# A change to a kernel

A Trainium2 kernel in raw Bass. Each change is traced through the code before it is run; then its result is given, and at the end why.

## The inputs

The reference program's inputs, by name, type and shape:

~~~text
L0_attn_x: float32 [4, 1024, 256]
L0_attn_Wq: float32 [256, 256]
L0_attn_Wk: float32 [256, 256]
L0_attn_Wv: float32 [256, 256]
L0_attn_Wf1: float32 [256, 32]
L0_attn_Wf2: float32 [32, 256]
L0_attn_Wbeta: float32 [256, 8]
L0_attn_Wog1: float32 [256, 32]
L0_attn_Wog2: float32 [32, 256]
L0_attn_norm_w: float32 [256]
L0_attn_Wo: float32 [256, 256]
L0_ffn_w1: float32 [8, 1024, 256]
L0_ffn_w2: float32 [8, 256, 512]
L0_ffn_router_w: float32 [8, 256]
~~~

## The kernel

This version passes the check below. Parts that the changes do not touch are left out, as marked.

~~~python
import numpy as np
from contextlib import ExitStack
from dataclasses import dataclass
import concourse.bass as bass
from concourse import mybir
F32 = mybir.dt.float32
I32 = mybir.dt.int32
U32 = mybir.dt.uint32
ALU = mybir.AluOpType
ACT = mybir.ActivationFunctionType
AX = mybir.AxisListType
P = 128
BATCH, SEQ, DIM = 4, 1024, 256
TOKENS = BATCH * SEQ
KCH = DIM // P
EXPERTS, INNER, TOPK = 8, 512, 2
# ... lines 17 to 19 left out
SLOTS = TOKENS * TOPK // P + EXPERTS - 1
PAIRS = SLOTS // 2
assert SLOTS == 2 * PAIRS + 1
SPARE_TILES = EXPERTS - 1
# ... lines 24 to 26 left out
XS_SPARE = EXPERTS * ROOM
XS_ROWS = XS_SPARE + SPARE_TILES * P
XW = DIM + 4
SUM_ROWS = TOKENS + P
GROUPS = 4
GT = TOKENS // P // GROUPS
LEAD, CHOSEN = 2, GROUPS - 1
HEADS, HD = 8, 32
HQ = P // HD
CHAINS = (HEADS // HQ) * BATCH
RANK = 32
EPS = 1e-6
CT = 16
SUB = 2 * CT
UN = 16
PT = CT * UN
PASSES = SEQ // PT
GS = CT + 1
# ... lines 45 to 51 left out
HS = 33 * SUB
FG = 2 * RANK + HEADS
def clear(nc, sems):
# ... lines 55 to 58 left out
    with nc.Block() as block:
        @block.sync
        def _(sp):
            for x in runs[0::3]:
                sp.sem_clear(x)
        @block.scalar
        def _(act):
            for x in runs[1::3]:
                act.sem_clear(x)
        @block.vector
        def _(dve):
            for x in runs[2::3]:
                dve.sem_clear(x)
def ffn_constants():
    c = {}
# ... lines 74 to 79 stand in the diff
        e, e * ROOM,
        np.arange(TOKENS // P) * P, np.arange(SLOTS),
    ]).astype(np.float32)
    c["row"] = np.repeat(row[None, :], P, 0)
# ... lines 84 to 90 stand in the diff
    link(dve.scalar_tensor_tensor(out=root[:, :], in0=tmp[:, :], scalar=1.5, in1=root[:, :], op0=ALU.add, op1=ALU.mult))
class Counting:
    def __init__(self, lasting, s_own):
        self.ones, self.row, self.s_own, self.links = lasting["ones"], lasting["row"], s_own, 0
        k = 64
        self.LT = self.row[:, 0:k]
        self.EXPERT, self.FIRST = (self.row[:, k + EXPERTS * i:k + EXPERTS * (i + 1)] for i in range(2))
# ... lines 98 to 103 left out
class Routing(Counting):
    def __init__(self, table, lasting, sb, sem, banks, rw, ident, rows, slot_u):
        super().__init__(lasting, sem("r_own"))
        self.rw, self.ident, self.lower = rw, ident, lasting["lower"]
        self.next, self.token = table.next, table.token
        self.rows, self.slot_u = rows, slot_u
        self.stats, self.xt = sb("stats", [P, GT, 6]), [sb(f"xt{i}", [P, KCH, P]) for i in range(2)]
# ... lines 111 to 115 left out
        self.sel, self.upto = sb("sel", [P, TOPK, GT, EXPERTS]), sb("upto", [P, EXPERTS, GT])
        self.slot_f, self.wtop = sb("slot_f", [P, TOPK, GT]), sb("wtop", [P, TOPK, GT])
        self.p_t, self.p_g, self.p_c = banks
# ... lines 119 to 132 stand in the diff
        return dve.tensor_copy(table.next[:, :], lasting["row"][:, 64 + EXPERTS:64 + 2 * EXPERTS])
    def stats_vector(self, dve, x, i):
        dve.bn_stats(self.stats[:, i, :], x[:, i, :]).then_inc(self.s_stat, 1)
    def moments_vector(self, dve, g):
# ... lines 137 to 139 left out
        dve.wait_ge(r.s_stat, GT * (g + 1))
# ... lines 141 to 186 left out
    def rank_vector(self, dve, g):
# ... lines 188 to 200 left out
        dve.tensor_scalar(r.both[:, :, :], r.rank[:, :, :], float(TOPK), None, ALU.is_lt).then_inc(r.s_both, 1)
# ... lines 202 to 230 left out
        before = r.p_c[g][0].rearrange("p (i e) -> p i e", e=EXPERTS)
# ... lines 232 to 252 left out
    def turn_scalar(self, act, g, std=None):
        r = self
        for i in range(GT):
# ... lines 256 to 261 left out
            act.copy(r.xt[n % 2][:, :, :].rearrange("p k t -> p (k t)"), r.p_t[n % 2][:, 0:DIM]).then_inc(r.s_xt, 1)
# ... lines 263 to 297 left out
    def late_turn_scalar(self, act, g, q):
# ... lines 299 to 301 left out
        for i in range(2):
            act.copy(r.xt[i][:, :, :].rearrange("p k t -> p (k t)"), r.late[:, i * DIM:(i + 1) * DIM]).then_inc(r.s_xt, 1)
# ... lines 304 to 310 left out
    def count_tensor(self, pe, g):
# ... lines 312 to 316 left out
        pe.matmul(r.p_c[g][0], r.lower[:, :], flat, start=True, stop=True).then_inc(r.s_cnt, 1)
        pe.matmul(r.p_c[g][1], r.ones[:, :], flat, start=True, stop=True).then_inc(r.s_cnt, 1)
# ... lines 319 to 322 left out
class Table:
# ... lines 324 to 335 left out
    def empty(self, pool, rows, part):
# ... lines 337 to 382 left out
    def rest_entries_vector(self, dve, r):
# ... lines 384 to 387 left out
        dve.tensor_copy(t.expert[:, t.full:SLOTS], t.tab_f[0:1, t.full:SLOTS]).then_inc(t.s_tab, 1)
        rest = t.tile_f[0:1, t.full:SLOTS]
        link(dve.tensor_scalar(rest, rest, t.used[0:1, 0:1], float(t.full), ALU.add, ALU.subtract))
        dve.tensor_copy(t.tile[:, t.full:SLOTS], rest).then_inc(t.s_tab, 1)
    def tail_rows(self, sp, e, empty, xs, s):
# ... lines 393 to 395 left out
        row = sp.value_load(self.tail[0:1, e:e + 1], min_val=0, max_val=XS_SPARE - P)
        sp.dma_start(xs[bass.ds(row, P), :], empty[:, :]).then_inc(s, 16)
def spare_rows(eng, empty, xs, s):
    for m in range(SPARE_TILES):
        eng.dma_start(xs[XS_SPARE + m * P:XS_SPARE + (m + 1) * P, :], empty[:, :]).then_inc(s, 16)
def ffn_first(nc, tag, x_in, x1, a, xs, pool_sems):
    with ExitStack() as ctx:
        sems = []
        def sb(name, shape, dt=F32):
            return ctx.enter_context(nc.sbuf_tensor(f"{tag}_{name}", shape, dt))
        def sem(name):
# ... lines 407 to 420 stand in the diff
        r = Routing(table, lasting, sb, sem, (psum[0:2], p_g, p_c), rw, ident, [sb(f"rows{i}", [P, GT, XW]) for i in range(GROUPS)],
                    [sb(f"slot_u{i}", [P, TOPK, GT], U32) for i in range(GROUPS)])
        def first_sync(sp):
            for g in range(GROUPS):
# ... lines 425 to 433 stand in the diff
                    sp.dma_start(token_rows(x1, b * SEQ + g * PT, PT // P), x[g][:, 2 * b:2 * b + 2, :]).then_inc(s_copy, 16)
            sp.wait_ge(table.s_zero, 2)
            spare_rows(sp, empty, xs, s_init)
            wts.load(sp, a, range(READY))
            sp.wait_ge(s_copy, 16 * BATCH * LEAD)
        def next_sync(sp, load):
            for m in range(2, AHEAD + 2):
                load(m, m % 2)
            wts.load(sp, a, range(READY, EXPERTS))
        def first_vector(dve):
            for g in range(CHOSEN + 1):
                dve.wait_ge(s_x[g], 16 * BATCH)
                for i in range(GT):
                    r.stats_vector(dve, x[g], i)
                r.moments_vector(dve, g)
# ... lines 449 to 455 stand in the diff
                    r.choose_vector(dve, g - 1)
                if g == LEAD:
                    table.full_vector(dve, r)
        def first_scalar(act):
            act.preload_act_table_set("natural_log_exp_and_others")
            r.std_scalar(act, 0)
            for g in range(CHOSEN + 1):
                if g > 0:
                    r.choose_scalar(act, g - 1)
                if g < CHOSEN:
# ... lines 466 to 479 stand in the diff
                scatter(pool, r.rows[g], r.slot_u[g], xs, pool_sems["scat"])
            pool.wait_ge(s_copy, 16 * BATCH * GROUPS)
# ... lines 482 to 488 stand in the diff
def ffn_second(nc, tag, a, table, x2, out, xs, pool_sems):
    with ExitStack() as ctx:
        sems = []
        def sb(name, shape, dt=F32):
            return ctx.enter_context(nc.sbuf_tensor(f"{tag}_{name}", shape, dt))
        def sem(name):
# ... lines 495 to 525 stand in the diff
            for g in range(GROUPS):
                rows = slice(g * TOKENS // GROUPS, (g + 1) * TOKENS // GROUPS)
                sp.dma_start(out[rows, :].rearrange("(p i) d -> p (i d)", p=P),
                             x2[rows, :].rearrange("(p i) d -> p (i d)", p=P)).then_inc(s_copy, 16)
# ... lines 530 to 536 stand in the diff
        clear(nc, sems)
def late_gate(psum):
    return psum[7][:, 0:GT * EXPERTS]
def late_counts(psum):
    return psum[7][:, P:P + GT * EXPERTS], psum[7][:, 2 * P:2 * P + GT * EXPERTS]
@dataclass
class Front:
# ... lines 544 to 550 left out
class Late:
    r: object
    g: int
    x: object
    s_x: object
    s_cst: object
    constants: int
    s_init: object
    spares: int
    empty: object
    scattered: int
    groups: list
    slots: object
# ... lines 564 to 573 left out
class Weights:
# ... lines 575 to 577 left out
    def load(self, sp, a, which):
        for e in which:
            if e > 0:
                sp.wait_ge(self.s, 32 * e)
            sp.dma_start(self.w1[:, e * 2048:(e + 1) * 2048].rearrange("p (k f) -> p k f", k=KCH), a["w1t"][e]).then_inc(self.s, 16)
            sp.dma_start(self.w2[:, e * 1024:(e + 1) * 1024].rearrange("p (k f) -> p k f", k=ICH), a["w2t"][e]).then_inc(self.s, 16)
def token_rows(t, first, count):
    return t[first:first + count * P, :].rearrange("(i p) d -> p i d", p=P)
def experts(nc, sb, sem, psum, a, ident, table, wts, xs, total, pool_sems, first_of, late, rows_ahead, finish=None):
# ... lines 587 to 600 left out
    r.late = psum[1]
# ... lines 602 to 615 left out
    def fetch(eng, copy, m, b, half):
        e = eng.value_load(table.expert[0:1, bass.ds(m, 1)], min_val=0, max_val=EXPERTS - 1)
        eng.wait_ge(wts.s, e * 32 + 32)
        src = w1[:, :].rearrange("p (e k s f) -> p e k s f", e=EXPERTS, k=KCH, s=2)[:, bass.ds(e, 1), :, half, :]
        copy(half_now[half][b][:, :, :], src.rearrange("p e k f -> p (e k) f")).then_inc(s_now[half], 1)
    with nc.Block() as block:
        @block.sync
        def _(sp):
            def load(m, b):
                if not early(m, ahead):
                    sp.wait_ge(s_xT, m - 1)
                    sp.wait_ge(s_wt, m - 1)
                t = sp.value_load(table.tile[0:1, bass.ds(m, 1)], min_val=0, max_val=XS_SPARE // P + SPARE_TILES - 1)
                sp.dma_start(tile(m, b), xs[bass.ds(t * P, P), :]).then_inc(s_ahead[m] if early(m, ahead - 2) else s_in[b], 16)
            first_of.sync(sp)
            sp.wait_ge(table.s_tab, 2)
            sp.wait_ge(pool_sems["scat"], late.scattered)
# ... lines 633 to 642 left out
            sp.wait_ge(late.s_init, 16 * (late.spares + EXPERTS))
            sp.wait_ge(pool_sems["late"], gathered)
# ... lines 645 to 654 left out
        def _(pe):
# ... lines 656 to 720 left out
        def _(act):
# ... lines 722 to 732 left out
            def step(m, b, last=False):
# ... lines 734 to 736 left out
                act.copy(rowsT[b][:, :], p_x).then_inc(s_xTs, 1)
# ... lines 738 to 759 left out
        def _(dve):
            def meta(m, j, b):
                arrived(dve, m, j, b)
                row = tile(m, b)
                if not early(m):
                    dve.wait_ge(s_ys, m - 1)
                dve.tensor_tensor(first[b][:, :], row[:, DIM + 3:DIM + 4], table.tab_f[:, bass.ds(m, 1)], ALU.is_equal).then_inc(s_first, 1)
                dve.tensor_copy(place_f[b][:, :], row[:, DIM:DIM + 1]).then_inc(s_place, 1)
# ... lines 768 to 788 left out
            def route(m):
                if m == at.stats:
                    dve.wait_ge(late.s_x, 16 * BATCH)
                    dve.wait_ge(late.s_cst, late.constants)
# ... lines 793 to 834 left out
        def _(pool):
            def step(m, j, b):
                pool.wait_ge(s_ys, m + 1)
                if not (isinstance(m, int) and m == 0):
                    pool.wait_ge(s_out[1 - b], 16 * j if b == 0 else 16 * j + 16)
                pool.sem_inc(s_go, 1)
                pool.indirect_dma_start(total, bass.IndirectOffsetOnAxis(ap=place[b][:, 0:1], axis=0), yout[b][:, :], None,
                                        compute_op=ALU.add).then_inc(s_out[b], 16)
            def route(m, n, at):
                if m == at:
                    pool.wait_ge(r.s_rows, n + 1)
                if at <= m < at + GT:
                    b = n % len(r.rows)
                    scatter(pool, r.rows[b], r.slot_u[b], xs, pool_sems["late"], range(m - at, m - at + 1))
            first_of.gpsimd(pool)
            last = (at.scatters + GT + 1) // 2
            for m in range(2 * last):
                for n in late.groups[:-1]:
                    route(m, n, 0)
                route(m, g, at.scatters)
                step(m, m // 2, m % 2)
            with pool.Fori(last, PAIRS) as j:
                for b in range(2):
                    step(2 * j + b, j, b)
            step(SLOTS - 1, PAIRS, 0)
            for b in range(2):
                pool.wait_ge(s_out[b], 16 * (PAIRS + 1 - b))
# ... lines 862 to 878 stand in the diff
        def last(name, shape, dt=F32):
            return ctx.enter_context(nc.sbuf_tensor(f"at_{name}", shape, dt))
        kept = []
        psum = [ctx.enter_context(nc.psum_tensor(f"at_bank{i}", [P, 512], F32)) for i in range(2)]
        wide = ctx.enter_context(nc.psum_tensor("at_wide", [P, 1024], F32))
        psum += [wide[:, 0:512], wide[:, 512:1024]]
        psum += [ctx.enter_context(nc.psum_tensor(f"at_bank{i}", [P, 512], F32)) for i in range(4, 8)]
        wq, wk, wv, wo = (last(n, [P, KCH, DIM]) for n in ("wq", "wk", "wv", "wo"))
# ... lines 887 to 896 stand in the diff
        eg, ek = last("eg", [P, CHAINS, UN * GS]), last("ek", [P, CHAINS, UN * GS])
        lf = ek
        fg = last("fg", [FG, BATCH * PT])
        kept_rows, kept_slots = last("kept_rows", [P, GT, XW]), last("kept_slots", [P, TOPK, GT], U32)
# ... lines 901 to 945 stand in the diff
            def sb(name, shape, dt=F32, at=scope):
                return at.enter_context(nc.sbuf_tensor(f"{tag}_{name}", shape, dt))
            def sem(name):
                sems.append(scope.enter_context(nc.semaphore(f"{tag}_{name}")))
                return sems[-1]
            return scope, sb, sem, sems
        def routing(sb, sem, banks):
            return Routing(table, lasting, sb, sem, banks, rw, ident, [kept_rows], [kept_slots])
        def fetched(sem):
            b = dict.fromkeys(("o", "xr", "xa", "ya", "stats"))
            b.update({n: sem(n) for n in ("pre", "nxt")})
# ... lines 957 to 960 left out
                b["xa"], b["ya"] = (sb(n, [P, BATCH * PT // P, DIM], at=z) for n in ("xa", "ya"))
                b["stats"] = sb("stats", [P, BATCH * PT // P, 6], at=z)
        def one(tag, s, nxt):
            scope, sb, sem, sems = emission(tag)
            with scope:
                b = fetched(sem)
                decays_and_triangles(nc, sb, sem, psum, s, env, nxt is None)
                with ExitStack() as z:
                    rows(sb, z, b, nxt is not None)
                    scan(nc, sb, sem, psum, s, env, b, nxt)
                    between(nc, sb, sem, psum, s, nxt, env, b, routing)
# ... lines 972 to 978 stand in the diff
            one("pass", s, s + 1)
        one("end", PASSES - 1, None)
        clear(nc, kept)
# ... lines 982 to 988 stand in the diff
    ends, begins = prev is not None, nxt is not None
    routes = ends and begins
    NT = BATCH * PT // P
    JOBS = [(t, w, g, c) for t, w in ((k, wk), (q, wq)) for g, c in QUARTERS]
    SQUARES = [psum[i] for i in (3, 2, 0, 1)]
    def rows(t, n, b, first=0):
        return t[bass.ds(first + b * SEQ + n * PT, PT), :].rearrange("(i p) d -> p i d", p=P)
    with ExitStack() as scope:
        def tb(name, shape, dt=F32):
# ... lines 998 to 1006 left out
        s_y, s_sqy, s_ssy, s_ly, s_ry, s_yn, s_wo, s_out = (sem("y" + n) for n in ("y", "sq", "ss", "l", "r", "n", "wo", "out"))
# ... lines 1008 to 1010 left out
        if routes:
            small = [psum[3][:, i * P:i * P + GT * EXPERTS] for i in (0, 2, 3)]
            r = routing(lambda n, sh, dt=F32: sb("r_" + n, sh, dt, at=scope), sem, (psum[0:2], small[0:1], [(small[1], small[2])]))
        with nc.Block() as block:
# ... lines 1015 to 1020 stand in the diff
                        sp.dma_start(rows(x2, prev, b), xr[:, 2 * b:2 * b + 2, :]).then_inc(s_st, 16)
                        stores += 16
                if stores:
                    sp.wait_ge(s_st, stores)
            @block.gpsimd
            def _(pool):
                if ends:
                    for j, (g, c) in enumerate(QUARTERS):
                        pool.wait_ge(s_y, j + 1)
                        if j >= 2:
                            pool.wait_ge(s_ssy, j - 1)
                        pool.tensor_tensor(sqy[j % 2][:, :], both(o, g, c), both(o, g, c), ALU.mult).then_inc(s_sqy, 1)
                if begins:
                    for j, (g, c) in enumerate(QUARTERS):
                        pool.wait_ge(s_ev, j + 1)
                        pool.tensor_tensor(sqk[j][:, :], both(k, g, c), both(k, g, c), ALU.mult).then_inc(s_sq, 1)
            @block.tensor
            def _(pe):
                def job(j):
                    t, w, g, c = JOBS[j]
                    if j >= 3:
                        pe.wait_ge(s_ev, j - 2)
                    for kc in range(KCH):
# ... lines 1044 to 1049 stand in the diff
                        pe.matmul(psum[4 + j][:, :], headsum[:, :], sqy[j % 2][:, :], start=True, stop=True).then_inc(s_ssy, 1)
                    for i in range(2 * j, 2 * j + 2) if begins else ():
                        pe.wait_ge(s_xn, i + 1)
                        if i >= 2:
                            pe.wait_ge(s_xt, i - 1)
                        for c in range(KCH):
                            t = pe.transpose(psum[i % 2][:, c * P:(c + 1) * P], xn[:, i, c * P:(c + 1) * P], ident[:, :])
                        t.then_inc(s_tr, 1)
                if ends:
                    pe.wait_ge(s_yn, 4)
                    for i in range(NT):
                        b, half = i // 2, i % 2
                        if i >= 2:
                            pe.wait_ge(s_out, i - 1)
                        for g in range(2):
                            t = pe.matmul(psum[2 + i % 2][:, 0:DIM], o[:, g * BATCH + b, half * P:(half + 1) * P], wo[:, g, :], start=(g == 0), stop=(g == 1))
# ... lines 1066 to 1071 stand in the diff
                                          start=(kc == 0), stop=(kc == KCH - 1))
                        t.then_inc(s_fg, 1)
                    pe.wait_ge(s_fgc, 2)
                    for j, (g, c) in enumerate(QUARTERS):
                        if ends:
                            pe.wait_ge(s_ly, j + 1)
                        pe.matmul(psum[4 + j][:, :], wrank[0:RANK, g * P:(g + 1) * P], fg[0:RANK, c * 512:(c + 1) * 512],
# ... lines 1079 to 1086 left out
                if begins:
                    for j in range(4, 8):
                        job(j)
                    for j in range(4):
# ... lines 1091 to 1094 left out
                        pe.matmul(SQUARES[j][:, :], headsum[:, :], sqk[j][:, :], start=True, stop=True).then_inc(s_ss, 1)
# ... lines 1096 to 1100 left out
            @block.scalar
            def _(act):
                def job(j):
                    t, w, g, c = JOBS[j]
                    act.wait_ge(s_mm, j + 1)
                    act.activation(both(t, g, c), psum[j % 3][:, :], ACT.Silu).then_inc(s_ev, 1)
                def turn(i):
# ... lines 1108 to 1113 stand in the diff
                    act.wait_ge(s_lv, 1)
                    act.activation(rstd[:, :], rstd[:, :], ACT.Exp, scale=-0.5).then_inc(s_std, 1)
                for j in range(4):
                    if ends:
# ... lines 1118 to 1120 left out
                        act.activation(ry[j % 2][:, :], psum[4 + j][:, :], ACT.Ln, bias=eps4[:, 0:1], scale=1.0 / HD).then_inc(s_ly, 1)
# ... lines 1122 to 1130 left out
                if begins:
                    act.wait_ge(s_fg, 1)
                    act.copy(fg[:, 0:512], psum[0][0:FG, :]).then_inc(s_fgc, 1)
                if routes:
                    r.std_scalar(act, 0)
                if begins:
                    act.wait_ge(s_fg, 2)
                    act.copy(fg[:, 512:1024], psum[1][0:FG, :]).then_inc(s_fgc, 1)
# ... lines 1139 to 1149 left out
                if begins:
# ... lines 1151 to 1157 left out
                    act.activation(fg[2 * RANK:FG, :], fg[2 * RANK:FG, :], ACT.Tanh, scale=0.5).then_inc(s_bt, 1)
# ... lines 1159 to 1161 left out
                    for first in (0, 2):
                        two = range(first, first + 2)
                        for j in two:
# ... lines 1165 to 1167 left out
                            act.activation(rn[j % 2][:, :], SQUARES[j][:, :], ACT.Ln, bias=epsk[:, 0:1]).then_inc(s_n1, 1)
# ... lines 1169 to 1172 left out
            def _(dve):
# ... lines 1174 to 1178 left out
                def log_f(j):
                    g, c = QUARTERS[j]
                    dve.wait_ge(s_l, j + 1)
                    dve.scalar_tensor_tensor(
# ... lines 1183 to 1188 stand in the diff
                    dve.tensor_tensor(dm[:, :], stats[:, :, 1], stats[:, :, 4], ALU.subtract)
                    link(dve.tensor_tensor(var[:, :], stats[:, :, 2], stats[:, :, 5], ALU.add))
                    dve.tensor_tensor(dm[:, :], dm[:, :], dm[:, :], ALU.mult)
# ... lines 1192 to 1208 left out
                if ends:
                    for i in range(NT + 1):
                        if i < NT:
                            dve.wait_ge(s_wo, i + 1)
                            dve.tensor_tensor(xr[:, i, :], xr[:, i, :], psum[2 + i % 2][:, 0:DIM], ALU.add).then_inc(s_out, 1)
# ... lines 1214 to 1224 left out
                if begins:
                    dve.wait_ge(s_bt, 1)
                    dve.tensor_scalar(fg[2 * RANK:FG, :], fg[2 * RANK:FG, :], 1.0, None, ALU.add).then_inc(s_beta, 1)
                    for j, (g, c) in enumerate(QUARTERS):
                        dve.wait_ge(s_n2, j + 1)
                        dve.tensor_tensor(both(k, g, c), both(k, g, c), rn[j % 2][:, :], ALU.mult).then_inc(s_kn, 1)
# ... lines 1231 to 1236 stand in the diff
    HALVES = CHAINS // 2
    with ExitStack() as outer:
        a_sb = sb("a_sb", [P, CHAINS * UN, PAIR * RW], at=outer)
# ... lines 1240 to 1249 left out
        with ExitStack() as scope:
# ... lines 1251 to 1259 left out
            kf, late = tb("kf", [P, PT]), tb("late", [P, 2, PT // 2])
            prod = [tb(f"prod{i}", [P, UN * FE]) for i in range(2)]
            if last:
                env["table"].room(tb, sem)
                counting = Counting(env["lasting"], sem("own"))
# ... lines 1265 to 1271 left out
            s_kf, s_lt, s_pr = sem("kf"), sem("late"), sem("pr")
# ... lines 1273 to 1292 left out
            with nc.Block() as block:
                @block.vector
                def _(dve):
                    def decay(n):
                        b, c = n % 2, chain(n)
                        if n < 2:
                            dve.tensor_copy(pmask[b], mask[:, 0:HG]).then_inc(s_pm, 1)
# ... lines 1300 to 1307 left out
                    def differences(n):
# ... lines 1309 to 1316 left out
                        dve.tensor_tensor(ek[:, c, :].rearrange("p (u s) -> p u s", s=GS),
                                          gs[b][:, :, CT:GS].to_broadcast([P, UN, GS]), gx[b], ALU.subtract).then_inc(s_d, 1)
# ... lines 1319 to 1352 left out
                def _(pool):
# ... lines 1354 to 1380 left out
                def _(act):
# ... lines 1382 to 1408 left out
                    def top(n, half):
                        j = n // 2
                        act.wait_ge(s_At, 2 * j + half + 1)
                        dst = a_top[:, :, :].rearrange("p (z n) x -> p n z x", z=2)
# ... lines 1413 to 1445 left out
                def _(pe):
# ... lines 1447 to 1481 left out
                def _(sp):
                    for n in range(CHAINS):
                        if n > 0:
                            regroup(sp, n - 1)
                        sp.wait_ge(s_tse, n + 1)
                        for x in range(4):
                            sp.dma_start(f_scr[chain(n), :, x * UN // 4 * FE:(x + 1) * UN // 4 * FE],
                                         fsum[n % 2][x * HD:x * HD + HQ, :]).then_inc(s_tst[n % 2], 16)
# ... lines 1490 to 1492 left out
def invert(nc, scope, sb, sem, psum, s, env, a_sb, a_top, tk, s_tk, regroup):
    ident, ta, mask, xT, fg, wv, wrank, v, gt = (env[n] for n in "ident ta mask xT fg wv wrank v gt".split())
    def tb(name, shape):
        return sb(name, shape, at=scope)
# ... lines 1497 to 1503 left out
    KEYS, GROUPS = 4 * LOW, 6 * LOW
# ... lines 1505 to 1532 left out
    def inverse(eng):
# ... lines 1534 to 1539 left out
        for size, m in enumerate(SIZES):
# ... lines 1541 to 1562 left out
            def zmult(x):
                kk = m - 1 - x
                dst = z if x == 0 else pv[x % 3]
# ... lines 1566 to 1580 left out
    with nc.Block() as block:
        @block.sync
        def _(sp):
            regroup(sp, CHAINS - 1)
        @block.gpsimd
        def _(pool):
            scatter(pool, env["kept_rows"], env["kept_slots"], env["xs"], env["pool_sems"]["scat"])
            pool.wait_ge(env["pool_sems"]["scat"], (s + 1) * (16 * TOPK * GT))
        @block.tensor
        def _(pe):
# ... lines 1591 to 1596 left out
            for n in range(12):
# ... lines 1598 to 1619 left out
                for cc in range(4):
                    src = aq[:, 4 * n + cc, :, :] if n < 4 else tc[:, 4 * (n - 4) + cc, :, :]
# ... lines 1622 to 1624 left out
        def _(act):
            def zeros(shape):
                return bass.AP(tensor=mask, offset=0, ap=[[UN * GS, P]] + [[0, n] for n in shape])
            def rest():
                for m in (1,) + SIZES:
                    blocks = HQ * SUB // (2 * m)
                    dst = bass.AP(tensor=tm, offset=m, ap=[[HQ * HS, P], [2 * m * (SUB + 1), blocks], [SUB, m], [1, m]])
# ... lines 1632 to 1635 left out
                for x in range(2):
                    dst = bass.AP(tensor=aq, offset=x, ap=[[HQ * CT * SUB, P], [SUB, HQ], [2 * (HQ * SUB + 2), CT // 2], [HQ * SUB + 2, 2]])
                    act.copy(dst, sums(2 + 2 * x, [[FE, HQ], [12, CT // 2], [1, 2]])).then_inc(s_aq, 1)
                dst = bass.AP(tensor=aq, offset=HQ * SUB, ap=[[HQ * CT * SUB, P], [SUB, HQ], [2 * HQ * SUB + 4, CT // 2], [1, 2]])
                act.copy(dst, sums(10, [[FE, HQ], [12, CT // 2], [1, 2]])).then_inc(s_aq, 1)
            for n in range(GROUPS):
# ... lines 1642 to 1647 left out
                for cc, cnt, isq, row0, i0, l0, width in runs(n):
                    for part, l in parts:
                        src = bank[part, :, cc:cc + cnt, l, l0:l0 + width]
                        dst = (aq[:, :, :, :].rearrange("p t h i -> p h t i") if isq else ngv)[part, :, row0:row0 + cnt, i0:i0 + width]
# ... lines 1652 to 1678 left out
        def _(dve):
            dve.memset(tm[:, :].rearrange("p (h j s) -> p h j s", h=HQ, s=SUB + 1)[:, :, :, 0:1], 1.0).then_inc(s_one, 1)
            dve.wait_ge(s_tk, 16 * CHAINS)
            dst = bass.AP(tensor=tm, offset=SUB, ap=[[HQ * HS, P], [4 * (SUB + 1), HQ * CT // 2], [2 * (SUB + 1), 2]])
            dve.tensor_copy(dst, sums(0, [[12, HQ * CT // 2], [1, 2]])).then_inc(s_diag, 1)
            dst = bass.AP(tensor=ng, offset=2 * SUB, ap=[[HQ * HS, P], [4 * (SUB + 1), HQ * CT // 2], [SUB, 2], [1, 2]])
            dve.tensor_copy(dst, sums(6, [[12, HQ * CT // 2], [2, 2], [1, 2]])).then_inc(s_fine, 1)
            dve.wait_ge(s_one, 1)
            dve.wait_ge(s_diag, 1)
            inverse(dve)
def scan(nc, sb, sem, psum, s, env, z, nxt):
    k, q, kb, v, eg, ek, ta, S = (env[n] for n in "k q kb v eg ek ta S".split())
    o, xa, stats, s_pre, s_nxt = (z[n] for n in ("o", "xa", "stats", "pre", "nxt"))
# ... lines 1692 to 1695 left out
    with ExitStack() as scope:
# ... lines 1697 to 1711 left out
        s_stat = sem("nstat")
        STAT = 6
        with nc.Block() as block:
            @block.sync
            def _(sp):
                if nxt is not None:
                    for b in range(BATCH):
                        sp.dma_start(xa[:, 2 * b:2 * b + 2, :], pass_rows(env["x1"], nxt, b)).then_inc(s_nxt, 16)
                for b in range(BATCH):
                    sp.wait_ge(s_S[1], 2 * b + 5)
                    sp.dma_start(z["xr"][:, 2 * b:2 * b + 2, :], pass_rows(env["x1"], s, b)).then_inc(s_pre, 16)
                sp.wait_ge(s_pre, 16 * BATCH)
            @block.gpsimd
            def _(pool):
                for i in range(2):
                    pool.memset(vi[i][:, :, :, 0:1], 0.0).then_inc(s_pad, 1)
                def stage(u, b, first):
                    def t(x, at=0, step=CT):
                        return x[:, :, bass.ds(u * step + at, CT)]
                    if not first:
                        pool.wait_ge(s_r[1], u - 1)
                        pool.wait_ge(s_kr, u - 1)
                        pool.wait_ge(s_Rt[1], u - 1)
                    keys = kq[b][:, :, 0:SUB].rearrange("p c (t r) -> p c t r", r=2)
                    ends = kd[b][:, :, :].rearrange("p c (t r) -> p c t r", r=2)
                    for r in range(2):
                        pool.tensor_tensor(keys[:, :, :, r], t(kb), t(eg, r, GS), ALU.mult)
                    pool.tensor_tensor(kq[b][:, :, SUB:KQ], t(q), t(eg, 1, GS), ALU.mult).then_inc(s_kq, 1)
                    pool.tensor_copy(vi[b][:, :, :, 1], t(v)).then_inc(s_vi, 1)
                    for r in range(2):
                        i = pool.tensor_tensor(ends[:, :, :, r], t(k), t(ek, r, GS), ALU.mult)
                    i.then_inc(s_kd, 1)
                for b in range(2):
                    stage(b, b, True)
                with pool.Fori(1, UN // 2) as j:
                    for b in range(2):
                        stage(2 * j + b, b, False)
            @block.tensor
            def _(pe):
# ... lines 1751 to 1785 left out
            def _(act):
                for f in range(2):
                    act.sem_inc(s_O[f], 1)
                def stage(u, b, first):
                    if not first:
                        act.wait_ge(s_d[1], u - 1)
                    row = ta[:, bass.ds(u, 1), :, :].rearrange("p a c j -> p (a c) j")
                    act.copy(tu[b][:, :, :], row[:, :, 0:SUB])
                    act.copy(ar[b][:, :, 0:CT], row[:, :, SUB:KQ]).then_inc(s_ta, 1)
                def step(u, b, first, last):
                    for f in range(2):
                        act.wait_ge(s_u[f], u + 1)
                        if not (isinstance(u, int) and u == 0):
                            act.wait_ge(s_d[f], u)
                        act.copy(U[f][:, :, :].rearrange("p c v -> p (c v)"), b_u[f]).then_inc(s_U[f], 1)
                    for f in range(2):
                        act.wait_ge(s_dS[f], u + 1)
                        act.copy(o[:, HC * f:HC * f + HC, bass.ds(u * CT, CT)], b_p[f][:, :, SUB:KQ]).then_inc(s_O[f], 1)
                    if not last:
                        stage(u + 2, b, False)
                for b in range(2):
                    stage(b, b, True)
                for b in range(2):
                    step(b, b, True, False)
                with act.Fori(1, UN // 2 - 1) as j:
                    for b in range(2):
                        step(2 * j + b, b, False, False)
                for b in range(2):
                    step(UN - 2 + b, b, False, True)
            @block.vector
            def _(dve):
# ... lines 1817 to 1863 left out
def macaron(nc, a, x, out):
    def scratch(name, shape):
        return nc.dram_tensor(name, shape, F32, kind="Internal").ap()
    with ExitStack() as ctx:
        pool_sems = [pool_dma_semaphores(nc, ctx, tag) for tag in ("pool1", "pool2")]
        x1, x2 = scratch("x1", [SUM_ROWS, DIM]), scratch("x2", [SUM_ROWS, DIM])
        xs = scratch("xs", [XS_ROWS + TOPK * GT * P, XW])
        ffn_first(nc, "ffn1", x, x1, a, xs, pool_sems[0])
        def sb(name, shape, dt=F32):
            return ctx.enter_context(nc.sbuf_tensor(f"table_{name}", shape, dt))
        table = Table(sb, lambda n: ctx.enter_context(nc.semaphore(f"table_{n}")), CHOSEN)
# ... lines 1875 to 1903 left out
~~~

## The check

Each version is built for the chip and then run in the instruction-level simulator with its race detector on. The run must end, and the outputs must be finite and agree with the reference within bounds. A version can fail by a data race, a semaphore race, a deadlock, NaN or inf, wrong values, a read of memory that it has not written, or a refusal by the build. The simulator fills memory that was never written with NaN and refuses most reads of bytes that still belong to an earlier tile. The race detector takes semaphore waits and drains, with what follows from them, as order. Queue order serves between TensorE's matmuls and transposes, except in the row-tile case below; on another engine it does not order a compute instruction's write after an earlier compute instruction's read, whatever the distance. It also counts as data races, when nothing orders them, two engines on one PSUM bank and 32-partition quadrant, reads included; two matmuls from different row tiles of one tiling mode into one bank and quadrant; and two Pool instructions in which different Q7 cores both read or both write the same 16 partitions, the cores being counted from each operand's start partition. A wait on an engine's compute instruction covers its earlier compute instructions. Most reads of SBUF or PSUM bytes last written under another tensor's name are refused, padding included.

## Change 1, to the kernel above

~~~diff
--- before.py
+++ after.py
@@ -74,6 +74,10 @@
     c["ident"] = np.eye(P, dtype=np.float32)
     c["lower"] = np.triu(np.ones((P, P), np.float32), 1)
     c["ones"] = np.ones((P, P), np.float32)
+    n = np.arange(P)
+    c["headsum"] = (n[:, None] // HD == n[None, :] // HD).astype(np.float32)
+    c["headcol"] = np.zeros((P, HD), np.float32)
+    c["headcol"][n, n // HD] = 1.0
     e = np.arange(EXPERTS)
     row = np.concatenate([
         (e[None, :] < e[:, None]).ravel(),
@@ -84,7 +88,16 @@
     p = np.arange(P, dtype=np.float32)[:, None]
     i = np.arange(GT, dtype=np.float32)[None, :]
     c["part"] = np.concatenate([p, p + SEQ * (i // (GT // BATCH)) + P * (i % (GT // BATCH))], 1).astype(np.float32)
-    return c
+    return {"consts": np.concatenate([c[n] for n in CONSTS], 1)}
+CONSTS = {"ident": P, "lower": P, "ones": P, "row": 64 + 2 * EXPERTS + TOKENS // P + SLOTS, "part": 1 + GT, "headsum": P, "headcol": HD}
+SHARED = sum(w for n, w in CONSTS.items() if not n.startswith("head"))
+def constants(sb, width):
+    tile, views, k = sb("consts", [P, width]), {}, 0
+    for n, w in CONSTS.items():
+        if k + w <= width:
+            views[n] = tile[:, k:k + w]
+        k += w
+    return tile, views
 def refine(dve, link, root, var, tmp):
     link(dve.tensor_tensor(tmp[:, :], root[:, :], root[:, :], ALU.mult))
     link(dve.scalar_tensor_tensor(out=tmp[:, :], in0=tmp[:, :], scalar=-0.5, in1=var[:, :], op0=ALU.mult, op1=ALU.mult))
@@ -119,14 +132,6 @@
         (self.s_stat, self.s_var, self.s_ln, self.s_std, self.s_xn, self.s_tr, self.s_xt, self.s_gate, self.s_sub, self.s_exp,
          self.s_both, self.s_cnt, self.s_rows) = (
             sem("r_" + n) for n in "stat var ln std xn tr xt gate sub exp both cnt rows".split())
-    @staticmethod
-    def lasting(sb, cst):
-        return {"lower": sb("lower", [P, P]), "ones": sb("ones", [P, P]), "row": sb("row", [P, cst["row"].shape[1]]),
-                "part": sb("part", [P, 1 + GT])}
-    @staticmethod
-    def load(sp, lasting, cst, s_cst):
-        for n in ("lower", "ones", "row", "part"):
-            sp.dma_start(lasting[n][:, :], cst[n]).then_inc(s_cst, 16)
     @staticmethod
     def start(dve, table, lasting):
         dve.tensor_copy(table.token[:, :], lasting["part"][:, 1:1 + GT])
@@ -407,14 +412,14 @@
             sems.append(ctx.enter_context(nc.semaphore(f"{tag}_{name}")))
             return sems[-1]
         psum = [ctx.enter_context(nc.psum_tensor(f"{tag}_bank{i}", [P, 512], F32)) for i in range(8)]
-        ident, rw = sb("ident", [P, P]), sb("rw", [P, KCH, EXPERTS])
+        consts, lasting = constants(sb, SHARED)
+        ident, rw = lasting["ident"], sb("rw", [P, KCH, EXPERTS])
         wts = Weights(sb, sem)
         table = Table(sb, sem, LEAD)
         s_cst, s_init, s_copy = sem("cst"), sem("init"), sem("copy")
         s_x = [sem(f"x{g}") for g in range(GROUPS)]
         x = [sb(f"x{i}", [P, GT, DIM]) for i in range(GROUPS)]
         empty = sb("empty", [P, XW])
-        lasting = Routing.lasting(sb, a)
         table.room(sb, sem)
         p_g = [psum[2 + g % 2][:, 0:GT * EXPERTS] for g in range(CHOSEN)] + [late_gate(psum)]
         p_c = [(psum[4][:, 0:GT * EXPERTS], psum[5][:, 0:GT * EXPERTS])] * CHOSEN + [late_counts(psum)]
@@ -425,9 +430,8 @@
                 for b in range(BATCH):
                     sp.dma_start(x[g][:, 2 * b:2 * b + 2, :], x_in[b * SEQ + g * PT:b * SEQ + (g + 1) * PT, :].rearrange("(i p) d -> p i d", p=P)).then_inc(s_x[g], 16)
                 if g == 0:
-                    sp.dma_start(ident[:, :], a["ident"]).then_inc(s_cst, 16)
+                    sp.dma_start(consts[:, :], a["consts"][:, 0:SHARED]).then_inc(s_cst, 16)
                     sp.dma_start(rw[:, :, :], a["rwt"]).then_inc(s_cst, 16)
-                    Routing.load(sp, lasting, a, s_cst)
             for g in range(GROUPS):
                 sp.wait_ge(s_x[g], 16 * BATCH)
                 for b in range(BATCH):
@@ -449,7 +453,7 @@
                 if g < CHOSEN:
                     r.norm_vector(dve, g, x[g])
                 if g == 0:
-                    dve.wait_ge(s_cst, 16 * 6)
+                    dve.wait_ge(s_cst, 16 * 2)
                     r.link(dve, Routing.start(dve, table, lasting))
                 if g > 0:
                     r.logits_vector(dve, g - 1)
@@ -466,14 +470,14 @@
                     r.turn_scalar(act, g, g + 1)
             act.preload_act_table_set("silu_and_others")
         def first_tensor(pe):
-            pe.wait_ge(s_cst, 16 * 6)
+            pe.wait_ge(s_cst, 16 * 2)
             r.gate_tensor(pe, 0)
             for g in range(1, CHOSEN):
                 r.gate_tensor(pe, g, g - 1)
             r.count_tensor(pe, CHOSEN - 1)
             pe.wait_ge(r.s_rows, CHOSEN)
         def first_gpsimd(pool):
-            pool.wait_ge(s_cst, 16 * 6)
+            pool.wait_ge(s_cst, 16 * 2)
             table.empty(pool, empty, lasting["part"][:, 0:1])
             for g in range(LEAD):
                 pool.wait_ge(r.s_rows, g + 1)
@@ -482,7 +486,7 @@
         spent = [t[:, :, :].rearrange("p i d -> p (i d)") for t in x[0:LEAD]]
         ahead = [spent[m % LEAD][:, m // LEAD * XW:(m // LEAD + 1) * XW] for m in range(AHEAD)]
         first = Front(first_sync, next_sync, first_vector, first_scalar, first_tensor, first_gpsimd)
-        late = Late(r, CHOSEN, x[CHOSEN], s_x[CHOSEN], s_cst, 16 * 6, s_init, SPARE_TILES, empty, 16 * TOPK * GT * LEAD,
+        late = Late(r, CHOSEN, x[CHOSEN], s_x[CHOSEN], s_cst, 16 * 2, s_init, SPARE_TILES, empty, 16 * TOPK * GT * LEAD,
                     [LEAD, CHOSEN], Slots(None, None, 0, 1, 6, 8, 9, 13))
         experts(nc, sb, sem, psum, a, ident, table, wts, xs, x1, pool_sems, first, late, ahead)
         clear(nc, sems)
@@ -495,31 +499,30 @@
             sems.append(ctx.enter_context(nc.semaphore(f"{tag}_{name}")))
             return sems[-1]
         psum = [ctx.enter_context(nc.psum_tensor(f"{tag}_bank{i}", [P, 512], F32)) for i in range(8)]
-        ident, rw, s_copy = sb("ident", [P, P]), sb("rw", [P, KCH, EXPERTS]), sem("copy")
-        s_id, s_cst, s_x, s_init = sem("id"), sem("cst"), sem("x"), sem("init")
+        consts, lasting = constants(sb, SHARED)
+        ident, rw, s_copy = lasting["ident"], sb("rw", [P, KCH, EXPERTS]), sem("copy")
+        s_cst, s_x, s_init = sem("cst"), sem("x"), sem("init")
         x, empty = sb("x", [P, GT, DIM]), sb("empty", [P, XW])
-        lasting = Routing.lasting(sb, a)
         table.room(sb, sem)
         r = Routing(table, lasting, sb, sem, (psum[0:2], [late_gate(psum)], [late_counts(psum)]), rw, ident,
                     [sb("rows", [P, GT, XW])], [sb("slot_u", [P, TOPK, GT], U32)])
         def first_sync(sp):
             wts.load(sp, a, range(1))
-            sp.dma_start(ident[:, :], a["ident"]).then_inc(s_id, 16)
+            sp.dma_start(consts[:, :], a["consts"][:, 0:SHARED]).then_inc(s_cst, 16)
+            sp.dma_start(rw[:, :, :], a["rwt"]).then_inc(s_cst, 16)
         def next_sync(sp, load):
             sp.wait_ge(wts.s, 32)
             for m in range(2, AHEAD + 2):
                 load(m, m % 2)
             for b in range(BATCH):
                 sp.dma_start(x[:, 2 * b:2 * b + 2, :], token_rows(x2, b * SEQ + CHOSEN * PT, PT // P)).then_inc(s_x, 16)
-            sp.dma_start(rw[:, :, :], a["rwt"]).then_inc(s_cst, 16)
-            Routing.load(sp, lasting, a, s_cst)
             wts.load(sp, a, range(1, EXPERTS))
         def first_scalar(act):
             act.preload_act_table_set("silu_and_others")
         def first_tensor(pe):
-            pe.wait_ge(s_id, 16)
+            pe.wait_ge(s_cst, 16 * 2)
         def first_gpsimd(pool):
-            pool.wait_ge(s_cst, 16 * 5)
+            pool.wait_ge(s_cst, 16 * 2)
             table.empty(pool, empty, lasting["part"][:, 0:1])
             pool.wait_ge(s_x, 16 * BATCH)
         def copy_out(sp):
@@ -530,7 +533,7 @@
             sp.wait_ge(s_copy, 16 * GROUPS)
         wts = Weights(sb, sem)
         first = Front(first_sync, next_sync, None, first_scalar, first_tensor, first_gpsimd)
-        late = Late(r, 0, x, s_x, s_cst, 16 * 5, s_init, 0, empty, 16 * TOPK * GT * PASSES,
+        late = Late(r, 0, x, s_x, s_cst, 16 * 2, s_init, 0, empty, 16 * TOPK * GT * PASSES,
                     [0], Slots(2, 4, 6, 7, 12, 14, 15, 19))
         ahead = [sb(f"ahead{i}", [P, XW])[:, :] for i in range(AHEAD)]
         experts(nc, sb, sem, psum, a, ident, table, wts, xs, x2, pool_sems, first, late, ahead, copy_out)
@@ -862,17 +865,20 @@
 def attn_constants():
     c = {}
     p = np.arange(P)
-    c["headsum"] = (p[:, None] // HD == p[None, :] // HD).astype(np.float32)
-    hc = np.zeros((P, HD), np.float32)
-    hc[p, p // HD] = 1.0
-    c["headcol"] = hc
     sel = np.zeros((HEADS, 2, P), np.float32)
     for g in range(2):
         sel[g * HQ + p // HD, g, p] = -1.0
     c["negsel"] = sel.reshape(HEADS, 2 * P)
-    n = np.arange(TOPK * GT).reshape(1, TOPK, GT)
-    c["unused"] = (XS_ROWS + n * P + p[:, None, None]).astype(np.uint32)
     return c
+@dataclass
+class Setup:
+    sync: object
+    scalar: object
+    vector: object
+    vector_end: object
+    s_const: object
+    s_w: object
+    loads: int
 def attn(nc, x1, x2, xs, w, f_scr, table, pool_sems):
     cst = w
     with ExitStack() as ctx:
@@ -887,10 +893,10 @@
         nw, rw = last("nw", [P, KCH]), last("rw", [P, KCH, EXPERTS])
         wcat = last("wcat", [P, KCH, FG])
         wrank = last("wrank", [P, DIM])
-        ident, headsum, headcol = last("ident", [P, P]), last("headsum", [P, P]), last("headcol", [P, HD])
+        consts, lasting = constants(last, sum(CONSTS.values()))
+        ident, headsum, headcol = (lasting[n] for n in ("ident", "headsum", "headcol"))
         epsk, eps4 = last("epsk", [P, 1]), last("eps4", [P, 1])
         mask = last("mask", [P, UN * GS])
-        lasting = Routing.lasting(last, cst)
         k, v, gt = (last(n, [P, CHAINS, PT]) for n in ("k", "v", "gt"))
         qb = last("qb", [P, 2, CHAINS, PT])
         kb, q = qb[:, 0, :, :], qb[:, 1, :, :]
@@ -901,45 +907,52 @@
         xT = gt[:, :, :].rearrange("p (k c) t -> p k (c t)", k=KCH)
         S = last("S", [P, CHAINS, HD])
         ta = last("ta", [P, UN, CHAINS, SUB + CT])
-        for n in ("w", "init", "stat", "in0", "in1"):
+        for n in ("w", "const", "init", "stat", "in0", "in1"):
             kept.append(ctx.enter_context(nc.semaphore(f"at_{n}")))
-        s_w, s_init, s_stat, *s_x = kept
+        s_w, s_const, s_init, s_stat, *s_x = kept
         begin = ctx.enter_context(ExitStack())
         first_rows = {n: begin.enter_context(nc.sbuf_tensor(f"begin_{n}", [P, BATCH * PT // P, DIM], F32)) for n in ("xa", "ya")}
         first_rows["stats"] = begin.enter_context(nc.sbuf_tensor("begin_stats", [P, BATCH * PT // P, 6], F32))
-        with nc.Block() as block:
-            @block.sync
-            def _(sp):
-                for b in range(BATCH):
-                    sp.dma_start(first_rows["xa"][:, 2 * b:2 * b + 2, :], token_rows(x1, b * SEQ, PT // P)).then_inc(s_x[b // 2], 16)
-                for dst, src in ((wq, "wq"), (wk, "wk"), (wv, "wv"), (wo, "wo"), (wcat, "wcat"), (rw, "rwt")):
-                    sp.dma_start(dst[:, :, :], w[src]).then_inc(s_w, 16)
-                sp.dma_start(wrank[0:RANK, :], w["wf2"]).then_inc(s_w, 16)
-                sp.dma_start(wrank[RANK:2 * RANK, :], w["wog2"]).then_inc(s_w, 16)
-                sp.dma_start(wrank[2 * RANK:FG, :], cst["negsel"]).then_inc(s_w, 16)
-                sp.dma_start(nw[:, :], w["nw"]).then_inc(s_w, 16)
-                for dst, src in ((ident, "ident"), (headsum, "headsum"), (headcol, "headcol")):
-                    sp.dma_start(dst[:, :], cst[src]).then_inc(s_w, 16)
-                Routing.load(sp, lasting, cst, s_w)
-                sp.dma_start(kept_slots[:, :, :], cst["unused"]).then_inc(s_w, 16)
-            @block.vector
-            def _(dve):
-                dve.memset(epsk[:, :], EPS)
-                dve.memset(eps4[:, :], 4 * EPS)
-                dve.memset(mask[:, :], 1.0).then_inc(s_init, 1)
-                dve.wait_ge(s_init, 1)
-                dve.memset(mask[:, :].rearrange("p (u s) -> p u s", s=GS)[:, :, 0:1], 0.0)
-                dve.memset(S[:, :, :], 0.0)
-                dve.memset(kept_rows[:, :, :], 0.0)
-                xa, stats = first_rows["xa"], first_rows["stats"]
-                for h in range(2):
-                    dve.wait_ge(s_x[h], 16 * BATCH // 2)
-                    for i in range(h * BATCH * PT // P // 2, (h + 1) * BATCH * PT // P // 2):
-                        dve.bn_stats(stats[:, i, :], xa[:, i, :]).then_inc(s_stat, 1)
-                dve.wait_ge(s_w, 16 * 18)
-                for c in range(KCH):
-                    dve.tensor_scalar(wo[:, c, :], wo[:, c, :], nw[:, c:c + 1], None, ALU.mult)
-                Routing.start(dve, table, lasting)
+        loads = 16 * 11
+        def setup_sync(sp):
+            for b in range(BATCH):
+                sp.dma_start(first_rows["xa"][:, 2 * b:2 * b + 2, :], token_rows(x1, b * SEQ, PT // P)).then_inc(s_x[b // 2], 16)
+            sp.dma_start(consts[:, :], cst["consts"]).then_inc(s_const, 16)
+            for dst, src in ((wcat, "wcat"), (wk, "wk"), (rw, "rwt")):
+                sp.dma_start(dst[:, :, :], w[src]).then_inc(s_w, 16)
+            sp.dma_start(nw[:, :], w["nw"]).then_inc(s_w, 16)
+            sp.wait_ge(s_w, loads)
+        def setup_scalar(act):
+            act.dma_start(wrank[0:RANK, :], w["wf2"]).then_inc(s_w, 16)
+            act.dma_start(wrank[RANK:2 * RANK, :], w["wog2"]).then_inc(s_w, 16)
+            act.dma_start(wrank[2 * RANK:FG, :], cst["negsel"]).then_inc(s_w, 16)
+            for dst, src in ((wq, "wq"), (wv, "wv"), (wo, "wo")):
+                act.dma_start(dst[:, :, :], w[src]).then_inc(s_w, 16)
+            act.wait_ge(s_init, 1)
+        def setup_vector(dve):
+            dve.memset(epsk[:, :], EPS)
+            dve.memset(eps4[:, :], 4 * EPS)
+            dve.memset(mask[:, :], 1.0).then_inc(s_init, 1)
+            dve.wait_ge(s_init, 1)
+            dve.memset(mask[:, :].rearrange("p (u s) -> p u s", s=GS)[:, :, 0:1], 0.0)
+            dve.memset(S[:, :, :], 0.0)
+            xa, stats = first_rows["xa"], first_rows["stats"]
+            for h in range(2):
+                dve.wait_ge(s_x[h], 16 * BATCH // 2)
+                for i in range(h * BATCH * PT // P // 2, (h + 1) * BATCH * PT // P // 2):
+                    dve.bn_stats(stats[:, i, :], xa[:, i, :]).then_inc(s_stat, 1)
+            dve.wait_ge(s_stat, BATCH * PT // P)
+        def setup_vector_end(dve):
+            dve.memset(kept_rows[:, :, :], 0.0)
+            dve.wait_ge(s_const, 16)
+            k0 = 64 + 2 * EXPERTS
+            dve.tensor_scalar(kept_slots[:, :, :].rearrange("p c i -> p (c i)"), lasting["row"][:, k0:k0 + TOPK * GT],
+                              lasting["part"][:, 0:1], float(XS_ROWS), ALU.add, ALU.add)
+            dve.wait_ge(s_w, loads)
+            for c in range(KCH):
+                dve.tensor_scalar(wo[:, c, :], wo[:, c, :], nw[:, c:c + 1], None, ALU.mult)
+            Routing.start(dve, table, lasting)
+        setup = Setup(setup_sync, setup_scalar, setup_vector, setup_vector_end, s_const, s_w, loads)
         env = locals()
         def emission(tag):
             scope, sems = ExitStack(), []
@@ -972,7 +985,7 @@
                 clear(nc, sems)
         scope, sb, sem, sems = emission("begin")
         with scope:
-            between(nc, sb, sem, psum, None, 0, env, {"o": None, "xr": None, **first_rows}, routing)
+            between(nc, sb, sem, psum, None, 0, env, {"o": None, "xr": None, **first_rows}, routing, setup)
             clear(nc, sems)
         begin.close()
         with nc.Fori(0, PASSES - 1) as s:
@@ -982,7 +995,7 @@
 QUARTERS = [(g, c) for g in range(2) for c in range(2)]
 def both(t, g, c):
     return t[:, g * BATCH + 2 * c:g * BATCH + 2 * c + 2, :].rearrange("p c t -> p (c t)")
-def between(nc, sb, sem, psum, prev, nxt, env, z, routing):
+def between(nc, sb, sem, psum, prev, nxt, env, z, routing, setup=None):
     (x2, xs, wq, wk, wo, wcat, wrank, ident, headsum, epsk, eps4, k, q, kb, gt, xT, fg, lf, table, pool_sems) = (
         env[n] for n in ("x2 xs wq wk wo wcat wrank ident headsum epsk eps4 k q kb gt xT fg lf table pool_sems").split())
     o, xr, xa, ya, stats = (z[n] for n in ("o", "xr", "xa", "ya", "stats"))
@@ -1015,6 +1028,8 @@
             @block.sync
             def _(sp):
                 stores = 0
+                if setup is not None:
+                    setup.sync(sp)
                 if ends:
                     for b in range(BATCH):
                         sp.wait_ge(s_out, 2 * b + 2)
@@ -1044,6 +1059,8 @@
                         i = pe.matmul(psum[j % 3][:, :], w[:, kc, g * P:(g + 1) * P], xT[:, kc, c * 512:(c + 1) * 512],
                                       start=(kc == 0), stop=(kc == KCH - 1))
                     i.then_inc(s_mm, 1)
+                if setup is not None:
+                    pe.wait_ge(setup.s_const, 16)
                 for j in range(4):
                     if ends:
                         pe.wait_ge(s_sqy, j + 1)
@@ -1066,6 +1083,8 @@
                         t.then_inc(s_wo, 1)
                 if begins:
                     pe.wait_ge(s_xt, NT)
+                    if setup is not None:
+                        pe.wait_ge(setup.s_w, setup.loads)
                     for c in range(2):
                         for kc in range(KCH):
                             t = pe.matmul(psum[c][0:FG, :], wcat[:, kc, :], xT[:, kc, c * 512:(c + 1) * 512],
@@ -1108,6 +1127,8 @@
                     act.wait_ge(s_tr, i + 1)
                     act.copy(xT[:, :, i * P:(i + 1) * P], psum[i % 2][:, 0:DIM].rearrange("p (k t) -> p k t", k=KCH)).then_inc(s_xt, 1)
                 act.preload_act_table_set("natural_log_exp_and_others")
+                if setup is not None:
+                    setup.scalar(act)
                 if begins:
                     act.wait_ge(s_var, 1)
                     act.activation(rstd[:, :], var[:, :], ACT.Ln).then_inc(s_lv, 1)
@@ -1183,6 +1204,8 @@
                         out=lf[:, g * BATCH + 2 * c:g * BATCH + 2 * c + 2, :].rearrange("p c (u s) -> p (c u) s", s=GS)[:, :, 1:GS],
                         in0=psum[4 + j][:, :].rearrange("p (u t) -> p u t", t=CT), scalar=0.0,
                         in1=lg[j][:, :].rearrange("p (u t) -> p u t", t=CT), op0=ALU.min, op1=ALU.subtract).then_inc(s_lf, 1)
+                if setup is not None:
+                    setup.vector(dve)
                 if begins:
                     dve.memset(lf[:, :, :].rearrange("p c (u s) -> p (c u) s", s=GS)[:, :, 0:1], 0.0)
                     dve.tensor_tensor(mean[:, :], stats[:, :, 1], stats[:, :, 4], ALU.add)
@@ -1231,6 +1254,8 @@
                         dve.wait_ge(s_kn, j + 1)
                         dve.wait_ge(s_bb, j + 1)
                         dve.tensor_tensor(both(kb, g, c), both(k, g, c), psum[4 + j][:, :], ALU.mult).then_inc(s_kb, 1)
+                if setup is not None:
+                    setup.vector_end(dve)
 def decays_and_triangles(nc, sb, sem, psum, s, env, last=False):
     (k, q, kb, qb, lf, eg, ek, mask, headcol, f_scr) = (
         env[n] for n in "k q kb qb lf eg ek mask headcol f_scr".split())
~~~

### Trace

1. The diff, hunk by hunk.
- `ffn_constants` gains `headsum` and `headcol`. It returns one array `consts`, with `CONSTS` widths, `SHARED` and `constants()`.
- `Routing.lasting` and `Routing.load` are removed.
- `ffn_first`: `ident` and the lasting views come from one tile. One consts DMA plus `rw` go on `s_cst`, and the waits change from 16*6 to 16*2.
- `ffn_second`: the same tile. `s_id` is gone, and `consts` and `rw` load in `first_sync`. Waits are 16*2.
- `attn_constants` drops `headsum`, `headcol` and `unused`. `Setup` is added.
- `attn`: tile `consts`, semaphore `s_const`, and `loads = 16 * 11`. The old setup block is split into four functions that run inside the first `between`.
- `between` takes `setup`. It calls `setup.sync`, `setup.scalar`, `setup.vector` and `setup.vector_end`, and adds two PE waits.

2. Widths of the constants tile.
- SLOTS = 4096*2/128 + 7 = 71.
- `row` = 64 + 16 + 32 + 71 = 183 and `part` = 9.
- SHARED = 128*3 + 183 + 9 = 576, and the total is 576 + 128 + 32 = 736.
- In `constants(sb, SHARED)`, `headsum` has k + w = 704 > 576 and is skipped. k becomes 704, and `headcol` gives 736 > 576, also skipped.
- The concatenation follows the order of `CONSTS`, so the slice `a["consts"][:, 0:SHARED]` matches the views.
- In `attn` the old separate tiles held 128*5 + 32 + 183 + 9 - 128 columns. Counting ident, headsum, lower and ones as 4*128 = 512, this gives 512 + 32 + 183 + 9 = 736. The space is unchanged.

3. `ffn_first`: how many increments reach `s_cst`? The old six were ident, rw and four from `Routing.load`. Now `consts` and `rw` give 32. `first_vector`, `first_tensor`, `first_gpsimd` and `Late` all name 16*2. Each waits for the full total, so neither DMA can be mistaken for the other.

4. `ffn_second`: `first_sync` issues both loads on `s_cst`, again 32. `first_tensor` used to wait for `s_id` 16 and now waits for 32, which `first_sync` supplies before any of its own waits: `wts.load(sp, a, range(1))` has e = 0 and so no wait. `first_gpsimd` waits 32, then `s_x` 64, which `next_sync` fills with four DMAs. No cycle shows here.

5. `kept_slots` was loaded from `unused` = XS_ROWS + n*P + p, with n = 0..15.
- It is now row columns 80..95, plus p from `part[:, 0:1]`, plus XS_ROWS.
- Columns 80 onward are `np.arange(32) * P`, so n*P for n = 0..15. The order c*GT + i equals n.
- The sums are small integers, well below the 2^24 up to which the Trainium skill's VectorE page says FP32 compute stays exact.
- Inputs are fp32, and the output is a U32 tile in SBUF. `dve.wait_ge(s_const, 16)` stands before the read. The values agree with the old ones.

6. Early reads in the `begin` block.
- `stats`: eight `bn_stats` increments (h = 0: i 0..3, h = 1: i 4..7), then `dve.wait_ge(s_stat, BATCH * PT // P)` = 8. This restores the order that the old block's end gave to the reads in `mean`.
- `s_x[h]`: two DMAs each, wait 32.
- `mask`: the first memset is waited for by `s_init` before the strided one.
- `ident` on PE: `pe.wait_ge(setup.s_const, 16)` comes before the transposes in the `for j in range(4)` loop. One DMA increments it.
- `eps4` and `epsk` on ScalarE: `act.wait_ge(s_init, 1)` stands on the third memset and, by the check's rule that a wait covers earlier instructions, covers the first two.

7. Weights on `s_w`: does `loads = 16 * 11` match the DMAs?
- `setup_sync`: `for dst, src in ((wcat, "wcat"), (wk, "wk"), (rw, "rwt"))` gives 3, and `nw` gives 1, for 4.
- `consts` increments `s_const`, not `s_w`.
- `setup_scalar`: `wf2`, `wog2`, `negsel` give 3, and `((wq, ...), (wv, ...), (wo, ...))` gives 3, for 6.
- Total 10, so the semaphore stops at 160.
- The waits are `sp.wait_ge(s_w, loads)`, `pe.wait_ge(setup.s_w, setup.loads)` and `dve.wait_ge(s_w, loads)`, all for 176.

8. Cross-check with the old count. The old code waited for 16*18: four `x1` loads were on `s_x`, then 6 + 3 + 1 + 3 + 4 + 1 = 18. Of these, ident, headsum, headcol, the four lasting tensors and `unused` are removed, which is 8. 18 - 8 = 10. Eleven would hold only if the `consts` DMA incremented `s_w`, and it does not.

9. Could another increment supply the missing 16? `s_w` belongs to `kept`. It was fully accounted for by the 18 old loads, and no added line outside `setup_sync` and `setup_scalar` touches it. The left-out lines are unchanged, and they added nothing that the old 18 needed. Nothing supplies it.

10. Progress in the `begin` block.
- Sync issues its 4 + 1 + 4 DMAs and stops at 176 for ever.
- PE performs the eight transposes, passes `s_xt` and stops before the `wcat` matmul into `psum[0]`.
- ScalarE then waits at `act.wait_ge(s_fg, 1)`, which that matmul should raise.
- The vector engine waits on the products of those steps.
- The block never ends, whatever the schedule.

11. Remaining places, briefly. `Routing.start` reads `row` and `part` after `s_const`. `wo` is scaled after the wait on `s_w`, and the begin block has `ends` false, so PE does not read `wo` there. `first_rows` stays allocated until `begin.close()`, as before. The ScalarE-issued DMAs are plain copies; the Trainium skill's DMA page gives those to the SP and ACT queues. No race shows ahead of the stop.

12. Weighing. The one fault found is the count of 176 against 160, certain on every schedule and met in the `begin` block right after the first FFN. The rest of the change closes on printed lines. The forecast is a hang on `s_w`, found when the simulator can no longer advance.

Verdict before the run: it deadlocks (chance of passing: 3 in 100).

### Result

The version deadlocked.

~~~text
DeadlockException: Deadlock detected!
simulate(): machine quiescent with 62 timeline(s) still parked — deadlock:
  core 0 I-4258: parked on SemWait { wait: SyncWait { sync_type: semaphore, id: 179, ant_name: Some("begin_ev"), wait_mode: sem_ge_imm, wait_value: Some(1), wait_reg: None }, receive_overhead_ns: 35 }
  core 0 I-4300: parked on SemWait { wait: SyncWait { sync_type: semaphore, id: 161, ant_name: Some("at_w"), wait_mode: sem_ge_imm, wait_value: Some(176), wait_reg: None }, receive_overhead_ns: 29 }
[cut]
~~~

## Trying a fix

Steps 7 to 9 found this fault. The wait on `at_w` for 176 is `loads = 16 * 11`, where ten loads give 160. `begin_ev` at 1 is `s_ev`, which follows from PE stopping there. The message is cut after two timelines; the other printed counts agree.

~~~diff
--- before.py
+++ after.py
@@ -914,5 +914,5 @@
         first_rows = {n: begin.enter_context(nc.sbuf_tensor(f"begin_{n}", [P, BATCH * PT // P, DIM], F32)) for n in ("xa", "ya")}
         first_rows["stats"] = begin.enter_context(nc.sbuf_tensor("begin_stats", [P, BATCH * PT // P, 6], F32))
-        loads = 16 * 11
+        loads = 16 * 10
         def setup_sync(sp):
             for b in range(BATCH):
~~~

The four loads of `setup_sync` and six of `setup_scalar` now meet the sync, PE and vector waits at exactly 160, so each still waits for every load. No space or increment is added. ScalarE issues its six loads before it waits on `s_init`, so no cycle shows. What remains is a fault in the rest of the begin block, the later passes or `ffn_second` that the stop hid; the printed lines show none. Chance of passing: 90 in 100.

The patched version passed the check.

The run confirms that 160 is the total that the `s_w` waits can meet, and that no further fault shows to the check behind the stop; the patched version was not run on a chip. The patch cures the fault: every wait still covers all ten loads, and no order or part of the change is given up. The printed lines show no second place to mend.

## Why change 1 failed

A wait for at least a count above the sum of all increments never ends, on any schedule; the code and the message decide it. Before the change, the wait for 16*18 matched 18 loads on `s_w`. A chip would hang there too: the Trainium skill's page on debugging hangs lists unsatisfiable semaphore waits as a cause of hangs. The chip case is not run.

The trace in hindsight. The forecast was right, and by the real cause. Step 7 decided it by counting the DMAs, and step 8 confirmed it from the old total.

Step 10 has one false count: "PE performs the eight transposes". There are eight token tiles, each transposed for `KCH` = 2 chunks, so 16 transposes; only `s_tr` counts to 8. The outcome does not depend on it.

The patched version keeps the rest of the change, which settles for the check the points the trace examined in the merged constants tile, the computed `kept_slots`, the 16*2 waits and the early `eps` and `ident` reads.

To carry over. When loads are merged, dropped or moved to another semaphore, recount the increments on each semaphore concerned, across every engine that issues them, against the count in every wait on it.
